# Expert feed-forward stage: the second bias and the routing weight moved off the tensor engine's output path, with the Scalar engine's schedule reordered

A Trainium2 kernel in raw Bass, reviewed for correctness before it was run.

## The reference

~~~python
import numpy as np
import jax
import jax.numpy as jnp
def _softmax(x, axis=-1):
    return jax.nn.softmax(x, axis=axis)
def _gelu(x):
    return jax.nn.gelu(x, approximate=True)
def _silu(x):
    return jax.nn.silu(x)
def _sigmoid(x):
    return jax.nn.sigmoid(x)
def _layernorm(x, axis=-1, eps=1e-05):
    m = jnp.mean(x, axis=axis, keepdims=True)
    v = jnp.var(x, axis=axis, keepdims=True)
    return (x - m) / jnp.sqrt(v + eps)
def _scatter_add(tgt, idx, src, axis=0):
    return tgt.at[idx].add(src)
def _segment_sum(src, seg, n):
    return jax.ops.segment_sum(src, seg, n)
kernel_name = 'mk_adaln_d2_jaxref_r4_48ee40'
def setup_inputs(seed: int=0):
    np.random.seed(seed)
    _w = jnp.asarray
    def _L0_attn_setup():
        import jax, jax.numpy as jnp
        import numpy as np
        B, N, C = (8, 1024, 256)
        key = jax.random.key(seed)
        k1, k2, k3 = jax.random.split(key, 3)
        x = jax.random.normal(k1, (B, N, C), dtype=jnp.float32)
        w_qkv = jax.random.normal(k2, (3 * C, C), dtype=jnp.float32) * C ** (-0.5)
        w_conv1 = jax.random.normal(k3, (C,), dtype=jnp.float32) * C ** (-0.5)
        return {'x': x, 'w_qkv': w_qkv, 'w_conv1': w_conv1}
    _L0_attn_in = _L0_attn_setup()
    def _L0_ffn_setup():
        import jax, jax.numpy as jnp
        import numpy as np
        CAP_FACTOR = 1.5
        key = jax.random.key(seed)
        ks = jax.random.split(key, 6)
        E, S, D, M = (48, 4, 256, 256)
        K = D // S
        x = jax.random.normal(ks[0], (4, 1024, D), dtype=jnp.float32)
        Wr = jax.random.normal(ks[1], (E, D), dtype=jnp.float32) * 0.02
        W1 = jax.random.normal(ks[2], (E, S, D, M), dtype=jnp.float32) * (1.0 / np.sqrt(D))
        b1 = jnp.zeros((E, S, M), dtype=jnp.float32)
        W2 = jax.random.normal(ks[3], (E, S, M, K), dtype=jnp.float32) * (1.0 / np.sqrt(M))
        b2 = jnp.zeros((E, S, K), dtype=jnp.float32)
        return {'x': x, 'Wr': Wr, 'W1': W1, 'b1': b1, 'W2': W2, 'b2': b2}
    _L0_ffn_in = _L0_ffn_setup()
    _L0_c = _w((lambda *s: np.random.randn(*s).astype(np.float32) * 0.05)(4, 256))
    _L0_wmod = _w((lambda *s: np.random.randn(*s).astype(np.float32) * 0.05)(256, 6 * 256) * 256 ** (-0.5))
    def _L1_attn_setup():
        import jax, jax.numpy as jnp
        import numpy as np
        B, N, D = (4, 1024, 256)
        H, DH = (16, 64)
        DFF = 1024
        M = 64
        EPS_KERN = 1e-06
        EPS_LN = 1e-06
        def _softmax_kernel_feats(data, proj, is_query):
            dn = 1.0 / jnp.sqrt(jnp.sqrt(jnp.float32(data.shape[-1])))
            ratio = 1.0 / jnp.sqrt(jnp.float32(proj.shape[0]))
            data_dash = jnp.einsum('bnhd,md->bnhm', data * dn, proj)
            diag = jnp.sum(jnp.square(data), axis=-1, keepdims=True) * (dn * dn) / 2.0
            if is_query:
                mx = jnp.max(data_dash, axis=-1, keepdims=True)
            else:
                mx = jnp.max(data_dash)
            return ratio * (jnp.exp(data_dash - diag - mx) + EPS_KERN)
        def _layernorm(x, g, b):
            mu = jnp.mean(x, axis=-1, keepdims=True)
            var = jnp.mean(jnp.square(x - mu), axis=-1, keepdims=True)
            return (x - mu) * jax.lax.rsqrt(var + EPS_LN) * g + b
        def _encoder_forward(x, Wq, Wk, Wv, Wo, proj, W1, b1, W2, b2, ln1_g, ln1_b, ln2_g, ln2_b):
            q = jnp.einsum('bnd,dhk->bnhk', x, Wq)
            k = jnp.einsum('bnd,dhk->bnhk', x, Wk)
            v = jnp.einsum('bnd,dhk->bnhk', x, Wv)
            qf = _softmax_kernel_feats(q, proj, True)
            kf = _softmax_kernel_feats(k, proj, False)
            kv = jnp.einsum('bnhm,bnhd->bhmd', kf, v)
            num = jnp.einsum('bnhm,bhmd->bnhd', qf, kv)
            den = jnp.einsum('bnhm,bhm->bnh', qf, jnp.sum(kf, axis=1))
            attn = num / den[..., None]
            attn_out = jnp.einsum('bnhd,hdo->bno', attn, Wo)
            out1 = _layernorm(x + attn_out, ln1_g, ln1_b)
            h = jax.nn.elu(out1 @ W1 + b1)
            ffn_out = h @ W2 + b2
            return _layernorm(out1 + ffn_out, ln2_g, ln2_b)
        key = jax.random.key(seed)
        ks = jax.random.split(key, 12)
        s = 0.02
        inp = {'x': jax.random.normal(ks[0], (B, N, D), jnp.float32), 'Wq': jax.random.normal(ks[1], (D, H, DH), jnp.float32) * s, 'Wk': jax.random.normal(ks[2], (D, H, DH), jnp.float32) * s, 'Wv': jax.random.normal(ks[3], (D, H, DH), jnp.float32) * s, 'Wo': jax.random.normal(ks[4], (H, DH, D), jnp.float32) * s, 'proj': jax.random.normal(ks[5], (M, DH), jnp.float32), 'W1': jax.random.normal(ks[6], (D, DFF), jnp.float32) * s, 'b1': jnp.zeros((DFF,), jnp.float32), 'W2': jax.random.normal(ks[7], (DFF, D), jnp.float32) * s, 'b2': jnp.zeros((D,), jnp.float32), 'ln1_g': jnp.ones((D,), jnp.float32), 'ln1_b': jnp.zeros((D,), jnp.float32), 'ln2_g': jnp.ones((D,), jnp.float32), 'ln2_b': jnp.zeros((D,), jnp.float32)}
        return inp
    _L1_attn_in = _L1_attn_setup()
    def _L1_ffn_setup():
        import jax, jax.numpy as jnp
        import numpy as np
        B, S, D_MODEL, D_FF = (4, 512, 256, 1024)
        def _quantum_transform(hidden, theta, w_real, w_imag):
            imag = w_imag * jnp.sin(theta + hidden * 0.1)
            quantum_phase = jnp.cos(theta) * w_real + jnp.sin(theta) * w_imag
            return hidden + quantum_phase * imag * 0.1
        key = jax.random.key(seed)
        ks = jax.random.split(key, 8)
        return {'x': jax.random.normal(ks[0], (B, S, D_MODEL), dtype=jnp.float32), 'W1': jax.random.normal(ks[1], (D_MODEL, D_FF), dtype=jnp.float32) * (1.0 / np.sqrt(D_MODEL)), 'b1': jnp.zeros((D_FF,), dtype=jnp.float32), 'quantum_phases': jax.random.normal(ks[2], (D_FF,), dtype=jnp.float32) * (2.0 * np.pi), 'quantum_weights_real': jax.random.normal(ks[3], (D_FF,), dtype=jnp.float32) * 0.1, 'quantum_weights_imag': jax.random.normal(ks[4], (D_FF,), dtype=jnp.float32) * 0.1, 'W2': jax.random.normal(ks[5], (D_FF, D_MODEL), dtype=jnp.float32) * (1.0 / np.sqrt(D_FF)), 'b2': jnp.zeros((D_MODEL,), dtype=jnp.float32)}
    _L1_ffn_in = _L1_ffn_setup()
    _L1_c = _w((lambda *s: np.random.randn(*s).astype(np.float32) * 0.05)(4, 256))
    _L1_wmod = _w((lambda *s: np.random.randn(*s).astype(np.float32) * 0.05)(256, 6 * 256) * 256 ** (-0.5))
    _d = {'L0_attn_x': _L0_attn_in['x'], 'L0_attn_w_qkv': _L0_attn_in['w_qkv'], 'L0_attn_w_conv1': _L0_attn_in['w_conv1'], 'L0_ffn_Wr': _L0_ffn_in['Wr'], 'L0_ffn_W1': _L0_ffn_in['W1'], 'L0_ffn_b1': _L0_ffn_in['b1'], 'L0_ffn_W2': _L0_ffn_in['W2'], 'L0_ffn_b2': _L0_ffn_in['b2'], 'L0_c': _L0_c, 'L0_wmod': _L0_wmod, 'L1_attn_Wq': _L1_attn_in['Wq'], 'L1_attn_Wk': _L1_attn_in['Wk'], 'L1_attn_Wv': _L1_attn_in['Wv'], 'L1_attn_Wo': _L1_attn_in['Wo'], 'L1_attn_proj': _L1_attn_in['proj'], 'L1_attn_W1': _L1_attn_in['W1'], 'L1_attn_b1': _L1_attn_in['b1'], 'L1_attn_W2': _L1_attn_in['W2'], 'L1_attn_b2': _L1_attn_in['b2'], 'L1_attn_ln1_g': _L1_attn_in['ln1_g'], 'L1_attn_ln1_b': _L1_attn_in['ln1_b'], 'L1_attn_ln2_g': _L1_attn_in['ln2_g'], 'L1_attn_ln2_b': _L1_attn_in['ln2_b'], 'L1_ffn_W1': _L1_ffn_in['W1'], 'L1_ffn_b1': _L1_ffn_in['b1'], 'L1_ffn_quantum_phases': _L1_ffn_in['quantum_phases'], 'L1_ffn_quantum_weights_real': _L1_ffn_in['quantum_weights_real'], 'L1_ffn_quantum_weights_imag': _L1_ffn_in['quantum_weights_imag'], 'L1_ffn_W2': _L1_ffn_in['W2'], 'L1_ffn_b2': _L1_ffn_in['b2'], 'L1_c': _L1_c, 'L1_wmod': _L1_wmod}
    _x0 = _d['L0_attn_x']
    _d['L0_attn_x'] = jax.random.normal(jax.random.fold_in(jax.random.key(seed), 1), (4, 1024, 256), dtype=_x0.dtype)
    del _x0
    return _d
def reference(L0_attn_x, L0_attn_w_qkv, L0_attn_w_conv1, L0_ffn_Wr, L0_ffn_W1, L0_ffn_b1, L0_ffn_W2, L0_ffn_b2, L0_c, L0_wmod, L1_attn_Wq, L1_attn_Wk, L1_attn_Wv, L1_attn_Wo, L1_attn_proj, L1_attn_W1, L1_attn_b1, L1_attn_W2, L1_attn_b2, L1_attn_ln1_g, L1_attn_ln1_b, L1_attn_ln2_g, L1_attn_ln2_b, L1_ffn_W1, L1_ffn_b1, L1_ffn_quantum_phases, L1_ffn_quantum_weights_real, L1_ffn_quantum_weights_imag, L1_ffn_W2, L1_ffn_b2, L1_c, L1_wmod):
    def _L0_attn_ref(x, w_qkv, w_conv1):
        import jax, jax.numpy as jnp
        import numpy as np
        B, N, C = (8, 1024, 256)
        b, n, c = x.shape
        scale = c ** (-0.5)
        qkv = jnp.einsum('bnc,dc->bnd', x, w_qkv)
        q = qkv[..., :c]
        k = qkv[..., c:2 * c]
        v = qkv[..., 2 * c:]
        agent = jnp.einsum('bnc,c->bn', q, w_conv1)
        agent_attn = jax.nn.softmax(jnp.einsum('bn,bnc->bc', agent * scale, k), axis=-1)
        agent_v = jax.nn.softmax(jnp.einsum('bc,bnc->bn', agent_attn, v), axis=-1)
        agent_v = jnp.einsum('bn,bnc->bc', agent_v, v)
        agent_tok = jax.nn.softmax(agent[:, :, None], axis=-1)
        return agent_tok * agent_v[:, None, :]
    def _L0_ffn_ref(x, Wr, W1, b1, W2, b2):
        import jax, jax.numpy as jnp
        import numpy as np
        CAP_FACTOR = 1.5
        orig_shape = x.shape
        D = x.shape[-1]
        E = Wr.shape[0]
        xf = x.reshape(-1, D)
        T = xf.shape[0]
        cap = int(CAP_FACTOR * T / E)
        logits = xf @ Wr.T
        vals, idx = jax.lax.top_k(logits.T, cap)
        w = jax.nn.softmax(vals, axis=-1)
        xg = xf[idx]
        h = jax.nn.gelu(jnp.einsum('ecd,esdm->ecsm', xg, W1) + b1[:, None], approximate=False)
        y = jnp.einsum('ecsm,esmk->ecsk', h, W2) + b2[:, None]
        y = y.reshape(E, cap, D) * w[..., None]
        out = jnp.zeros_like(xf).at[idx.reshape(-1)].add(y.reshape(-1, D))
        return out.reshape(orig_shape)
    def _L1_attn_ref(x, Wq, Wk, Wv, Wo, proj, W1, b1, W2, b2, ln1_g, ln1_b, ln2_g, ln2_b):
        import jax, jax.numpy as jnp
        import numpy as np
        B, N, D = (4, 1024, 256)
        H, DH = (16, 64)
        DFF = 1024
        M = 64
        EPS_KERN = 1e-06
        EPS_LN = 1e-06
        def _softmax_kernel_feats(data, proj, is_query):
            dn = 1.0 / jnp.sqrt(jnp.sqrt(jnp.float32(data.shape[-1])))
            ratio = 1.0 / jnp.sqrt(jnp.float32(proj.shape[0]))
            data_dash = jnp.einsum('bnhd,md->bnhm', data * dn, proj)
            diag = jnp.sum(jnp.square(data), axis=-1, keepdims=True) * (dn * dn) / 2.0
            if is_query:
                mx = jnp.max(data_dash, axis=-1, keepdims=True)
            else:
                mx = jnp.max(data_dash)
            return ratio * (jnp.exp(data_dash - diag - mx) + EPS_KERN)
        def _layernorm(x, g, b):
            mu = jnp.mean(x, axis=-1, keepdims=True)
            var = jnp.mean(jnp.square(x - mu), axis=-1, keepdims=True)
            return (x - mu) * jax.lax.rsqrt(var + EPS_LN) * g + b
        def _encoder_forward(x, Wq, Wk, Wv, Wo, proj, W1, b1, W2, b2, ln1_g, ln1_b, ln2_g, ln2_b):
            q = jnp.einsum('bnd,dhk->bnhk', x, Wq)
            k = jnp.einsum('bnd,dhk->bnhk', x, Wk)
            v = jnp.einsum('bnd,dhk->bnhk', x, Wv)
            qf = _softmax_kernel_feats(q, proj, True)
            kf = _softmax_kernel_feats(k, proj, False)
            kv = jnp.einsum('bnhm,bnhd->bhmd', kf, v)
            num = jnp.einsum('bnhm,bhmd->bnhd', qf, kv)
            den = jnp.einsum('bnhm,bhm->bnh', qf, jnp.sum(kf, axis=1))
            attn = num / den[..., None]
            attn_out = jnp.einsum('bnhd,hdo->bno', attn, Wo)
            out1 = _layernorm(x + attn_out, ln1_g, ln1_b)
            h = jax.nn.elu(out1 @ W1 + b1)
            ffn_out = h @ W2 + b2
            return _layernorm(out1 + ffn_out, ln2_g, ln2_b)
        return _encoder_forward(x, Wq, Wk, Wv, Wo, proj, W1, b1, W2, b2, ln1_g, ln1_b, ln2_g, ln2_b)
    def _L1_ffn_ref(x, W1, b1, quantum_phases, quantum_weights_real, quantum_weights_imag, W2, b2):
        import jax, jax.numpy as jnp
        import numpy as np
        B, S, D_MODEL, D_FF = (4, 512, 256, 1024)
        def _quantum_transform(hidden, theta, w_real, w_imag):
            imag = w_imag * jnp.sin(theta + hidden * 0.1)
            quantum_phase = jnp.cos(theta) * w_real + jnp.sin(theta) * w_imag
            return hidden + quantum_phase * imag * 0.1
        hidden = jnp.einsum('bsd,df->bsf', x, W1) + b1
        q = _quantum_transform(hidden, quantum_phases, quantum_weights_real, quantum_weights_imag)
        act = jax.nn.relu(q)
        return jnp.einsum('bsf,fd->bsd', act, W2) + b2
    x = L0_attn_x
    mod = (_silu(L0_c) @ L0_wmod).reshape(L0_c.shape[0], 6, 1, -1)
    sa, ca, ga, sb, cb, gb = (mod[:, 0], mod[:, 1], mod[:, 2], mod[:, 3], mod[:, 4], mod[:, 5])
    ga = (2 * (ga >= 0) - 1) * jnp.maximum(jnp.abs(ga), 0.25)
    gb = (2 * (gb >= 0) - 1) * jnp.maximum(jnp.abs(gb), 0.25)
    h = _layernorm(x, axis=-1) * (1 + ca) + sa
    x = x + ga * _L0_attn_ref(h, L0_attn_w_qkv, L0_attn_w_conv1)
    h = _layernorm(x, axis=-1) * (1 + cb) + sb
    x = x + gb * _L0_ffn_ref(h, L0_ffn_Wr, L0_ffn_W1, L0_ffn_b1, L0_ffn_W2, L0_ffn_b2)
    mod = (_silu(L1_c) @ L1_wmod).reshape(L1_c.shape[0], 6, 1, -1)
    sa, ca, ga, sb, cb, gb = (mod[:, 0], mod[:, 1], mod[:, 2], mod[:, 3], mod[:, 4], mod[:, 5])
    ga = (2 * (ga >= 0) - 1) * jnp.maximum(jnp.abs(ga), 0.25)
    gb = (2 * (gb >= 0) - 1) * jnp.maximum(jnp.abs(gb), 0.25)
    h = _layernorm(x, axis=-1) * (1 + ca) + sa
    x = x + ga * _L1_attn_ref(h, L1_attn_Wq, L1_attn_Wk, L1_attn_Wv, L1_attn_Wo, L1_attn_proj, L1_attn_W1, L1_attn_b1, L1_attn_W2, L1_attn_b2, L1_attn_ln1_g, L1_attn_ln1_b, L1_attn_ln2_g, L1_attn_ln2_b)
    h = _layernorm(x, axis=-1) * (1 + cb) + sb
    x = x + gb * _L1_ffn_ref(h, L1_ffn_W1, L1_ffn_b1, L1_ffn_quantum_phases, L1_ffn_quantum_weights_real, L1_ffn_quantum_weights_imag, L1_ffn_W2, L1_ffn_b2)
    return x
_drawn_inputs = setup_inputs
def setup_inputs(seed=0):
    import zlib
    import numpy as np
    out = dict(_drawn_inputs(seed))
    spreads = {'L0_ffn_b1': (0.0, 0.8),
     'L0_ffn_b2': (0.0, 2.0),
     'L1_attn_b1': (0.0, 1.594),
     'L1_attn_b2': (0.0, 0.352),
     'L1_attn_ln1_g': (1.0, 0.567),
     'L1_attn_ln1_b': (0.0, 0.355),
     'L1_attn_ln2_g': (1.0, 0.6),
     'L1_attn_ln2_b': (0.0, 0.333),
     'L1_ffn_b1': (0.0, 0.48),
     'L1_ffn_b2': (0.0, 0.322)}
    factors = {'L0_ffn_Wr': 8.0,
     'L0_ffn_W1': 8.0,
     'L0_ffn_W2': 8.0,
     'L1_attn_Wq': 64.0,
     'L1_attn_Wk': 8.0,
     'L1_attn_Wv': 6.716,
     'L1_attn_Wo': 6.695,
     'L1_attn_proj': 64.0,
     'L1_ffn_quantum_phases': 64.0,
     'L1_ffn_quantum_weights_real': 64.0,
     'L1_ffn_quantum_weights_imag': 64.0,
     'L1_attn_W1': 2.704}
    for name, (base, spread) in spreads.items():
        noise = np.random.default_rng([zlib.crc32(name.encode()), seed]).standard_normal(out[name].shape)
        drawn = base * np.exp(spread * noise) if base else spread * noise
        out[name] = jnp.asarray(drawn.astype(out[name].dtype))
    for name, factor in factors.items():
        out[name] = (out[name] * factor).astype(out[name].dtype)
    return out
~~~

## The kernel before

This version passed the check below.

Parts that the change does not touch are left out, as marked.

~~~python
from contextlib import ExitStack
import concourse.bass as bass
from concourse import mybir
ALU = mybir.AluOpType
ACT = mybir.ActivationFunctionType
AX = mybir.AxisListType
F32 = mybir.dt.float32
F32R = mybir.dt.float32r
U32 = mybir.dt.uint32
P = 128
B, N, D = 4, 1024, 256
T = B * N
NT = T // P
TB = N // P
KD = D // P
G = 4
GT = G * P
NG = NT // G
E, S, M = 48, 4, 256
KS = D // S
CAP = int(1.5 * T / E)
H, DH, MF = 16, 64, 64
HD = H * DH
CH = HD // P
DFF = 1024
CF = DFF // P
LN_EPS = 1e-5
ENC_EPS = 1e-6
KERN_EPS = 1e-6
DN = float(DH) ** -0.25
GATE_MIN = 0.25
SA, CA, GA, SB, CB, GB = range(6)
PI2_HI, PI2_LO = 6.28125, 0.0019353071795864769
ROUND = 12582912.0
LOWEST = -3.0e38
class Steps:
    def __init__(self, eng, sem, base=0):
        self.eng, self.sem, self.base, self.n = eng, sem, base, 0
    def start(self, base):
# ... lines 40 to 43 left out
    def sync(self):
        self.eng.wait_ge(self.sem, self.base + self.n)
    def __call__(self, ins):
        self.mark(ins)
        self.sync()
def batches(eng, body):
    with eng.Fori(0, B - 1) as b:
        body(b, False)
    body(B - 1, True)
def wait_apart(eng, sem, value, passed):
    eng.wait_ge(sem, value)
    eng.sem_inc(passed, 1)
class Maker:
    def __init__(self, nc, ctx):
        self.nc, self.ctx, self.signals = nc, ctx, []
    def sb(self, name, shape, dt=F32):
        return self.ctx.enter_context(self.nc.sbuf_tensor(name, shape, dt))
    def ps(self, name, shape, dt=F32):
        return self.ctx.enter_context(self.nc.psum_tensor(name, shape, dt))
    def sem(self, name):
        handle = self.nc.alloc_semaphore(name=name)
# ... lines 65 to 70 left out
def layer_norm_stats(v, mv_spare, st, mv, var, tiles, x_tile, eps, var_ready):
# ... lines 72 to 77 left out
    v.sync()
    v.eng.tensor_scalar(var[:, 0:tiles], mv[:, 0:tiles, 1], eps, None, ALU.add).then_inc(var_ready, 1)
def rsqrt_rows(pool, rstd, var, minus_half, tiles, rstd_ready):
    pool.tensor_tensor(rstd[:, 0:tiles], var[:, 0:tiles], minus_half[:, 0:tiles], ALU.pow).then_inc(rstd_ready, 1)
def setup(nc, mk, g, a):
    with ExitStack() as ctx:
# ... lines 84 to 101 left out
        with nc.Block() as block:
            @block.sync
            def _(sp):
# ... lines 105 to 109 left out
                for l in range(2):
                    sp.wait_ge(rows_done, l + 1)
                    sp.dma_start(g.mod_dram[l], rows[:, l].rearrange("b s d -> b (s d)")).then_inc(rows_out, 16)
                    if l == 0:
                        sp.wait_ge(rows_out, 16)
                        sp.dma_start(g.modb[:], g.mod_dram[0].partition_broadcast(P)).then_inc(g.modb_in, 16)
                sp.wait_ge(rows_out, 32)
                sp.wait_ge(x_in, 16)
            @block.scalar
            def _(act):
                act.dma_start(g.wqkv[:], a["L0_attn_w_qkv"].rearrange("(j p) c -> p j c", p=P)).then_inc(w_in, 16)
                act.dma_start(g.wconv[:], a["L0_attn_w_conv1"].rearrange("(j p) -> p j", p=P),
                              allow_slow_non_contiguous=True).then_inc(w_in, 16)
                act.wait_ge(c_in, 32)
                act.activation(c_exp[:], c_rows[:], ACT.Exp, scale=-1.0).then_inc(exp_done, 1)
                act.wait_ge(w_in, 32)
            @block.gpsimd
            def _(pool):
# ... lines 128 to 177 left out
def agent_attention(nc, mk, g):
    with ExitStack() as ctx:
# ... lines 180 to 212 left out
        with nc.Block() as block:
            @block.vector
            def _(dve):
# ... lines 216 to 233 left out
                def body(b, last):
# ... lines 235 to 243 left out
                    dve.wait_ge(mix_done, b + 1)
                    dve.tensor_scalar(masked[:, 1], masked[:, 0], float(D) ** -0.5, None, ALU.mult).then_inc(masked_ready, 1)
                    assert last or v.n == per, v.n
                dve.sem_inc(mix_done, 1)
# ... lines 248 to 262 left out
            def _(act):
                act.wait_ge(w_done, 1)
                act.activation(wkT[:], w_ps[:, 0, :].rearrange("p (k d) -> p k d", k=KD), ACT.Copy).then_inc(w_copied, 1)
                act.activation(wvT[:], w_ps[:, 1, :].rearrange("p (k d) -> p k d", k=KD), ACT.Copy).then_inc(w_copied, 1)
            @block.tensor
            def _(pe):
# ... lines 269 to 298 left out
        with nc.Block() as block:
# ... lines 300 to 376 left out
            def _(pe):
# ... lines 378 to 395 left out
                pe.transpose(tiny_ps[0:B, 128:256], peak[:], g.ident[:]).then_inc(row_max, 1)
                pe.wait_ge(peak_ready, 1)
                pe.matmul(tiny_ps[:, 256:256 + B], g.ones[0:B, :], peak_diag[:], start=True, stop=True).then_inc(peak_done, 1)
                pe.wait_ge(neg_ready, 1)
                pe.wait_ge(sums_done, 1)
                pe.matmul(tiny_ps[:, 260:260 + B], g.ones[:], part_sum[:], start=True, stop=True)
                with pe.Fori(0, B) as b:
                    pe.wait_ge(masked2, b + 1)
                    for j in range(TB):
                        last = pe.matmul(mix_ps[0:B, bass.ds(b, 1), :], masked[:, 0, j, :], h[:, bass.ds(b * TB + j, 1), :],
                                         start=(j == 0), stop=(j == TB - 1))
                    last.then_inc(mix2, 1)
                pe.wait_ge(sums_done, 2)
                mixT_of(mix, mixT2_done)
                pe.wait_ge(spread2_done, 1)
                for b in range(B):
                    for k in range(KD):
                        last = pe.matmul(wide_ps[:, b, :], mixT_b[:, k, b, :], wvT[:, k, :],
                                         start=(k == 0), stop=(k == KD - 1))
                last.then_inc(value_done, 1)
RING = 8
TOP = 8
def expert_choice(nc, mk, g, a):
    HALF = T // 2
    LOW = 64
    ROWS = LOW + E
    with ExitStack() as ctx:
        t = Maker(nc, ctx)
        w1 = t.sb("w1", [P, RING, S, KD, M])
        w2 = t.sb("w2", [P, RING, S, KD, KS])
        b2_row = t.sb("b2_row", [1, RING, D])
        b1T = t.sb("b1T", [P, E * S, KD])
        index = t.sb("index", [P, E], U32)
        weight = t.sb("weight", [P, E])
        h_dram = nc.dram_tensor("h_dram", (T, D), F32, kind="Internal").ap()
        sum_dram = nc.dram_tensor("sum_dram", (T, D), F32, kind="Internal").ap()
        w_in = [mk.sem(f"w_in{q}") for q in range(RING)]
        mod = g.modb[:].rearrange("p b (s d) -> p b s d", s=6)
        def load_expert(eng, e, q):
            eng.dma_start(w1[:, q], a["L0_ffn_W1"][bass.ds(e, 1)].rearrange("a s (p k) m -> p (a s) k m", k=KD)).then_inc(w_in[q], 16)
            eng.dma_start(w2[:, q], a["L0_ffn_W2"][bass.ds(e, 1)].rearrange("a s (p k) n -> p (a s) k n", k=KD)).then_inc(w_in[q], 16)
            eng.dma_start(b2_row[:, q, :], a["L0_ffn_b2"][bass.ds(e, 1)].rearrange("a s n -> a (s n)")).then_inc(w_in[q], 16)
        with ExitStack() as c2:
            r = Maker(nc, c2)
            logits = r.sb("logits", [ROWS, HALF])
            with ExitStack() as c3:
                t = Maker(nc, c3)
                hg = t.sb("hg", [P, 2, G, D])
                hT = t.sb("hT", [P, 2, KD, GT])
                wr = t.sb("wr", [E, D])
                wrT = t.sb("wrT", [P, KD, E])
                b1_rows = t.sb("b1_rows", [2 * E, 2, M])
                zero = t.sb("zero", [P, 2048])
                st, mv, var, rstd = (t.sb("st1", [P, G, 6]), t.sb("mv1", [P, G, 2]), t.sb("var1", [P, G]),
                                     t.sb("rstd1", [P, G]))
                tp = t.ps("tp1", [P, 2, KD, GT])
                lp = t.ps("lp1", [P, 2, GT])
                own, var_ready, rstd_ready, h_ready = (mk.sem("ec_dve"), mk.sem("ec_var"), mk.sem("ec_rstd"),
                                                       mk.sem("ec_h"))
                turned, hT_ready, logits_done, logits_out = (mk.sem("ec_turned"), mk.sem("ec_hT"), mk.sem("ec_logits"),
                                                             mk.sem("ec_logits_out"))
                normalised = mk.sem("ec_normalised")
                h_out = [mk.sem("ec_h_out0"), mk.sem("ec_h_out1")]
                small_in, zeroed, zero_out, wrT_done, wrT_copied = (mk.sem("ec_small_in"), mk.sem("ec_zeroed"),
                                                                    mk.sem("ec_zero_out"), mk.sem("ec_wrT"),
                                                                    mk.sem("ec_wrT_copied"))
                with nc.Block() as block:
                    @block.sync
                    def _(sp):
                        with sp.Fori(0, B) as b:
                            for k in range(2):
                                sp.wait_ge(h_ready, 2 * b + k + 1)
# ... lines 468 to 472 left out
                    def _(act):
# ... lines 474 to 478 left out
                        act.wait_ge(wrT_done, 1)
                        act.activation(wrT[:], lp[:, 0, 0:KD * E].rearrange("p (k e) -> p k e", k=KD), ACT.Copy).then_inc(wrT_copied, 1)
                        act.activation(b1T[:].rearrange("p (i r) k -> p k i r", i=2),
                                       tp[:, 1, 0, 0:2 * 2 * 2 * E].rearrange("p (k i r) -> p k i r", k=KD, i=2),
                                       ACT.Copy).then_inc(wrT_copied, 1)
                        for half in range(2):
                            with act.Fori(0, B // 2) as i:
                                for k in range(2):
                                    n = 2 * i + k + half * NG // 2
                                    act.wait_ge(turned, n + 1 + 2)
                                    act.activation(hT[:, k], tp[:, k], ACT.Copy).then_inc(hT_ready, 1)
                                    act.wait_ge(logits_done, n + 1)
                                    rows = slice(LOW * half, LOW * half + E)
                                    act.activation(logits[rows, bass.ds((2 * i + k) * GT, GT)], lp[rows, k, :],
                                                   ACT.Copy).then_inc(logits_out, 1)
                        act.wait_ge(zero_out, 64)
                    @block.gpsimd
# ... lines 496 to 551 left out
            with ExitStack() as c3:
# ... lines 553 to 565 left out
                with nc.Block() as block:
# ... lines 567 to 576 left out
                    def _(dve):
# ... lines 578 to 584 left out
                        v(dve.tensor_copy(at_f[:], at[:]))
                        v(dve.tensor_scalar(at_f[LOW:ROWS, :], at_f[LOW:ROWS, :], float(HALF), None, ALU.add))
                        dve.sem_inc(found, 1)
                        dve.wait_ge(ranked, 1)
# ... lines 589 to 600 left out
                        v(dve.tensor_tensor(best[:], best[:], take[:], ALU.subtract))
                        dve.sem_inc(expd, 1)
                        dve.wait_ge(summed, 1)
                        v(dve.reciprocal(take[:], sum_ps[:, 0:E]))
                        v(dve.tensor_tensor(weight[:], best[:], take[:], ALU.mult))
                    @block.scalar
                    def _(act):
                        act.wait_ge(expd, 1)
                        act.activation(best[:], best[:], ACT.Exp).then_inc(expd_done, 1)
                    @block.tensor
                    def _(pe):
                        pe.wait_ge(found, 1)
                        pe.transpose(rank_ps[:, 0:ROWS], top[:], g.ident[0:ROWS, 0:ROWS])
                        pe.transpose(rank_ps[:, ROWS:2 * ROWS], at_f[:], g.ident[0:ROWS, 0:ROWS]).then_inc(ranked, 1)
                        pe.wait_ge(copied, 1)
                        pe.wait_ge(row0, 2)
                        pe.matmul(peak_ps[:, 0:E], rank0[:], both[:, 0, 0:E], start=True, stop=True)
                        pe.matmul(peak_ps[:, E:2 * E], rank0[:], both[:, 0, LOW:ROWS], start=True, stop=True)
                        pe.matmul(low_ps[:, 0:E], g.flip[:], both[:, 0, LOW:ROWS], start=True, stop=True)
                        pe.matmul(low_ps[:, E:2 * E], g.flip[:], both[:, 1, LOW:ROWS], start=True, stop=True).then_inc(lowered, 1)
                        pe.wait_ge(expd_done, 1)
                        pe.matmul(sum_ps[:, 0:E], g.ones[:], best[:], start=True, stop=True).then_inc(summed, 1)
        with ExitStack() as c2:
            t = Maker(nc, c2)
            XG = 8
            slot = t.sb("slot", [P, XG, 1], U32)
            xg = t.sb("xg", [P, XG, D])
            xT = t.sb("xT", [P, 2, KD, P])
            pre = t.sb("pre", [P, 2, S * KD, P])
            act_h = t.sb("act_h", [P, 2, S * KD, P])
            y = t.sb("y", [P, 2, D])
            x_ps = t.ps("x_ps", [P, 2, 512])
            h_ps = t.ps("h_ps", [P, 2, S * KD, P])
            y_ps = t.ps("y_ps", [P, 2, 512])
            xg_in = [mk.sem(f"xg_in{q}") for q in range(XG)]
            slot_set, turned, xT_ready, up_done, biased, gelu_done, down_done, y_ready, added = (
                mk.sem("slot_set"), mk.sem("xg_turned"), mk.sem("xT_ready"), mk.sem("up_done"), mk.sem("biased"),
                mk.sem("gelu_done"), mk.sem("down_done"), mk.sem("y_ready"), mk.sem("added"))
            carried, y_free = mk.sem("pool_carried"), mk.sem("y_free")
            LAST = E // RING - 1
            def bodies(eng, body):
                with eng.Fori(0, LAST) as i:
                    for q in range(RING):
                        body(i * RING + q, q, False)
                for q in range(RING):
                    body(LAST * RING + q, q, True)
            with nc.Block() as block:
                @block.sync
                def _(sp):
                    with sp.Fori(0, LAST) as i:
                        for q in range(RING):
                            e = i * RING + q
                            sp.wait_ge(down_done, e + 1)
                            load_expert(sp, e + RING, q)
                @block.gpsimd
                def _(pool):
                    def carry_wait(n):
                        pool.wait_ge(carried, n + 1)
                        pool.tensor_tensor(g.pool_spare[:], g.minus_half[:, 0:1], g.minus_half[:, 0:1],
                                           ALU.add).then_inc(carried, 1)
                    def gather(e, q, n):
                        pool.tensor_copy(slot[:, q], index[:, bass.ds(e, 1)]).then_inc(slot_set, 1)
                        pool.wait_ge(slot_set, e + 1)
                        carry_wait(n)
                        pool.indirect_dma_start(out=xg[:, q, :], out_offset=None, in_=h_dram,
                                                in_offset=bass.IndirectOffsetOnAxis(ap=slot[:, q], axis=0)).then_inc(xg_in[q], 16)
                    pool.sem_inc(carried, 1)
                    pool.sem_inc(y_free, 2)
                    pool.sem_inc(turned, 1)
                    for e in range(XG - 1):
                        gather(e, e, e)
                    def body(e, q, last):
                        pool.wait_ge(y_ready, e + 1)
                        carry_wait(XG - 1 + 2 * e - (max(0, q + XG - 1 - RING) if last else 0))
                        pool.indirect_dma_start(out=sum_dram, out_offset=bass.IndirectOffsetOnAxis(ap=slot[:, q % XG], axis=0),
                                                in_=y[:, q % 2, :], in_offset=None, compute_op=ALU.add).then_inc(added, 16)
                        if not last or q + XG - 1 < RING:
                            pool.wait_ge(turned, e + 1)
                            gather(e + XG - 1, (q + XG - 1) % XG, XG + 2 * e)
                        pool.wait_ge(added, 16 * (e + 1))
                        pool.sem_inc(y_free, 1)
                    bodies(pool, body)
                    pool.wait_ge(added, 16 * E)
                @block.scalar
                def _(act):
                    def x_copy(e, q):
                        act.wait_ge(turned, e + 2)
                        act.activation(xT[:, q % 2], x_ps[:, q % 2, 0:D].rearrange("p (k n) -> p k n", k=KD), ACT.Copy).then_inc(xT_ready, 1)
                    x_copy(0, 0)
                    def body(e, q, last):
                        if not last or q + 1 < RING:
                            x_copy(e + 1, q + 1)
                        act.wait_ge(biased, e + 1)
                        act.activation(act_h[:, q % 2], pre[:, q % 2], ACT.Gelu).then_inc(gelu_done, 1)
                    bodies(act, body)
                @block.vector
                def _(dve):
                    def bias(e, q):
                        dve.wait_ge(up_done, e + 1)
                        dve.tensor_tensor(pre[:, q % 2], h_ps[:, q % 2],
                                          b1T[:, bass.ds(e * S, S), :].rearrange("p s k -> p (s k)").unsqueeze(2)
                                          .to_broadcast([P, S * KD, P]), ALU.add).then_inc(biased, 1)
                    bias(0, 0)
                    def body(e, q, last):
                        if not last or q + 1 < RING:
                            bias(e + 1, q + 1)
                        dve.wait_ge(down_done, e + 1)
                        dve.wait_ge(y_free, e + 1)
                        dve.tensor_scalar(y[:, q % 2, :], y_ps[:, q % 2, 0:D], weight[:, bass.ds(e, 1)], None,
                                          ALU.mult).then_inc(y_ready, 1)
                    bodies(dve, body)
                @block.tensor
                def _(pe):
                    def turn(e, q):
                        pe.wait_ge(xg_in[q % XG], 16 * (q // XG + 1) + (e - q) * (16 // XG))
                        for k in range(KD):
                            last = pe.transpose(x_ps[:, q % 2, k * P:(k + 1) * P], xg[:, q % XG, k::KD], g.ident[:])
                        last.then_inc(turned, 1)
                    def up(e, q):
                        pe.wait_ge(w_in[q], 48 + (e - q) * (48 // RING))
                        pe.wait_ge(xT_ready, e + 1)
                        for s in range(S):
                            for c in range(KD):
                                for k in range(KD):
                                    last = pe.matmul(h_ps[:, q % 2, s * KD + c, :], w1[:, q, s, k, c::KD], xT[:, q % 2, k, :],
                                                     start=(k == 0), stop=(k == KD - 1))
                        last.then_inc(up_done, 1)
                    def down(e, q):
                        pe.wait_ge(gelu_done, e + 1)
                        pe.matmul(y_ps[:, q % 2, 0:D], g.ones[0:1, :], b2_row[:, q, :], start=True, stop=False)
                        for s in range(S):
                            cols = slice(s * KS, (s + 1) * KS)
                            for c in range(KD):
                                last = pe.matmul(y_ps[:, q % 2, cols], act_h[:, q % 2, s * KD + c, :], w2[:, q, s, c, :],
                                                 start=False, stop=(s == S - 1 and c == KD - 1))
                        last.then_inc(down_done, 1)
                    turn(0, 0)
                    up(0, 0)
                    turn(1, 1)
                    def body(e, q, last):
                        if not last or q + 1 < RING:
                            up(e + 1, (q + 1) % RING)
                        if not last or q + 2 < RING:
                            turn(e + 2, (q + 2) % RING)
                        down(e, q)
                    bodies(pe, body)
        with ExitStack() as c2:
            t = Maker(nc, c2)
            PARTS = 4
            part = t.sb("part", [P, PARTS, G, D])
            part_in = [mk.sem(f"part_in{i}") for i in range(PARTS)]
            used, own = mk.sem("part_used"), mk.sem("part_dve")
            with nc.Block() as block:
                @block.sync
                def _(sp):
                    sp.sem_inc(used, PARTS)
                    with sp.Fori(0, NG // PARTS) as r:
                        for i in range(PARTS):
                            n = r * PARTS + i
                            sp.wait_ge(used, n + 1)
                            sp.dma_start(part[:, i], sum_dram[bass.ds(n * GT, GT), :]
                                         .rearrange("(t p) d -> p t d", p=P)).then_inc(part_in[i], 16)
                @block.vector
                def _(dve):
                    with dve.Fori(0, NG // PARTS) as r:
# ... lines 766 to 773 left out
class Heads:
    USES = KD + CH
    SQ = 4
# ... lines 777 to 791 left out
    def load(self, sp, w):
        sp.dma_start(self.raw.rearrange("p (k n) -> p k n", k=KD), w.rearrange("(k p) h d -> p k (h d)", p=P)).then_inc(self.w_in, 16)
    def start_act(self, act):
        act.sem_inc(self.free, 2)
        act.sem_inc(self.diag_copied, 1)
        act.sem_inc(self.diag_done, 1)
        act.wait_ge(self.w_in, 16)
        act.activation(self.flat(self.w[0]), self.raw, ACT.Copy).then_inc(self.w_high, 1)
    def copy(self, act, n, k):
        uses = n * self.USES
        for c in range(KD):
            act.wait_ge(self.full, uses + c + 1)
            act.activation(self.turned[0][:, c, :], self.ring[:, c, :], ACT.Copy).then_inc(self.turned_high, 1)
        for c in range(CH):
            act.wait_ge(self.full, uses + KD + c + 1)
            act.activation(self.scaled[:, c, :], self.ring[:, c % 2, :], ACT.Copy, scale=DN)
            act.wait_ge(self.diag_done, n * CH + max(c - self.SQ + 1, 0) + 1)
            act.activation(self.squares[:, c % self.SQ, :], self.ring[:, c % 2, :], ACT.Square, scale=DN).then_inc(self.free, 1)
    def copy_diag(self, act, n, k):
        act.wait_ge(self.diag_done, (n + 1) * CH + 1)
        act.activation(self.half_diag[:, k].rearrange("p j h -> p (j h)"), self.diag_ps[:, 0:G * H], ACT.Copy).then_inc(self.diag_copied, 1)
    def weights_low(self, dve):
        dve.wait_ge(self.w_high, 1)
# ... lines 815 to 820 left out
    def diag(self, pe, n, c, half_heads):
# ... lines 822 to 827 left out
        last.then_inc(self.diag_done, 1)
    def project(self, pe, n, rows, ident, half_heads, before=None):
        uses = n * self.USES
        def take(i):
# ... lines 832 to 857 left out
def performer(nc, mk, g, a):
    USES = Heads.USES
    with ExitStack() as ctx:
        t = Maker(nc, ctx)
        h_dram = nc.dram_tensor("h1_dram", (T, D), F32, kind="Internal").ap()
        y_dram = nc.dram_tensor("y1_dram", (T, D), F32, kind="Internal").ap()
# ... lines 864 to 870 left out
        with ExitStack() as c1:
# ... lines 872 to 877 left out
            with ExitStack() as c2:
                t = Maker(nc, c2)
                RING = 4
# ... lines 881 to 899 left out
                TURNS = NG // RING
                def groups(eng, body):
                    with eng.Fori(0, TURNS - 1) as r:
                        for i in range(RING):
# ... lines 904 to 906 left out
                with nc.Block() as block:
                    @block.sync
                    def _(sp):
                        for k in range(2):
                            sp.dma_start(proj2[:, k, :], a["L1_attn_proj"]).then_inc(proj_in, 16)
                        sp.dma_start(g.modb[:], g.mod_dram[1].partition_broadcast(P)).then_inc(mod_in, 16)
                        heads.load(sp, a["L1_attn_Wk"])
                        sp.dma_start(wv[:], a["L1_attn_Wv"].rearrange("(k p) h d -> p k (h d)", p=P)).then_inc(wide_in, 16)
# ... lines 915 to 924 left out
                    def _(pool):
# ... lines 926 to 928 left out
                        def keys(n):
                            pool.wait_ge(carried, n + 1)
                            pool.wait_ge(peak_part, n + 1)
                            pool.tensor_tensor(g.pool_spare[:], tile_peak[:], tile_peak[:], ALU.add).then_inc(carried, 1)
                            pool.partition_all_reduce(g.pool_max[:], tile_peak[:], P, bass.bass_isa.ReduceOp.max).then_inc(peak_all, 1)
                        pool.sem_inc(carried, 1)
# ... lines 935 to 944 left out
                    def _(dve):
# ... lines 946 to 990 left out
                        def refer(v, n, k, b):
# ... lines 992 to 995 left out
                            else:
                                v(dve.tensor_copy(neg_peak[:], so_far))
                                v(dve.tensor_tensor(so_far, so_far, g.pool_max[:], ALU.max))
                                v(dve.tensor_tensor(ratio[:], neg_peak[:], so_far, ALU.subtract))
                            dve.tensor_scalar(neg_peak[:], so_far, -1.0, None, ALU.mult).then_inc(neg_ready, 1)
                        def add_sums(v, n, k, b, ref=None):
                            for c in range(CH):
                                if c == 2 and ref:
# ... lines 1004 to 1027 left out
                        PREP, SHIFT, SUMS = 3 * G + 1, 2 * G + 1, 2 * CH
# ... lines 1029 to 1104 left out
            with ExitStack() as c2:
# ... lines 1106 to 1120 left out
                with nc.Block() as block:
# ... lines 1122 to 1162 left out
                    def _(act):
                        act.wait_ge(alpha_in, 1)
                        act.activation(alpha[:], alpha[:], ACT.Exp).then_inc(alpha_done, 1)
                        with act.Fori(0, B) as b:
                            act.wait_ge(turned, b + 1)
                            act.activation(sumsT[:, 0:CH // 2], big_ps[:, 0:CH // 2], ACT.Copy).then_inc(turned_out, 1)
                            act.wait_ge(kv_done, b + 1)
                            act.activation(kv[0:DH, :, 0:MF], kv_ps[0:DH, :, 0:MF], ACT.Copy).then_inc(kv_ready, 1)
                            act.activation(kv[DH:P, :, MF:P], kv_ps[DH:P, :, MF:P], ACT.Copy).then_inc(kv_ready, 1)
                            act.wait_ge(out_done, b + 1)
                            act.activation(kv_out[:, bass.ds(b, 1), 0:CH // 2, :].rearrange("p a c n -> p (a c n)"),
                                           big_ps[:, 0:CH // 2].rearrange("p c k n -> p (c k n)"), ACT.Copy).then_inc(out_copied, 1)
                    @block.tensor
                    def _(pe):
# ... lines 1177 to 1200 left out
        with ExitStack() as c2:
# ... lines 1202 to 1222 left out
            with nc.Block() as block:
                @block.sync
                def _(sp):
# ... lines 1226 to 1229 left out
                    load(1, 1)
                    sp.dma_start(ln2_b[:, 0, :], a["L1_attn_ln2_b"].partition_broadcast(P)).then_inc(ln2_b_in, 16)
                    def body(b, last):
                        for k in range(2):
# ... lines 1234 to 1263 left out
                def _(dve):
# ... lines 1265 to 1267 left out
                    PER = 6
# ... lines 1269 to 1314 left out
                def _(act):
# ... lines 1316 to 1325 left out
                    def body(b, last):
                        for j in range(TB):
# ... lines 1328 to 1332 left out
                            act.wait_ge(turned, n + 1 + 2)
                            act.activation(qnT[:, j % 2], turn_ps[:], ACT.Copy).then_inc(turned_out, 1)
                            if not last or j + 2 < TB:
                                exp(n + 2, j)
# ... lines 1337 to 1383 left out
RINGS = 6
TURNS = KD
USES = TURNS + CF
HALVES = 2 * G
PAIRS = G // 2
# ... lines 1389 to 1394 left out
class Ffn:
    WORK = 4
# ... lines 1397 to 1421 left out
    def weights_high_part(self, act):
        act.wait_ge(self.weights_in, 32)
        act.activation(self.w1[0][:], self.raw1(), ACT.Copy).then_inc(self.weights_high, 1)
    def weights_low_part(self, dve):
        dve.wait_ge(self.weights_high, 1)
# ... lines 1427 to 1451 left out
    def back_down(self, pe, n, h):
# ... lines 1453 to 1460 left out
        if j % 2 == 1 and part == 1:
            last.then_inc(self.down_done, 1)
    def tensor_program(self, pe, rows, ident):
        self.turn(pe, 0, rows(0), ident)
# ... lines 1465 to 1476 left out
    def hidden_free(self, dve, m):
        if m >= 2 * CF and m % CF == 0:
            dve.wait_ge(self.down_done, PAIRS * (m // CF - 1))
def elu_ffn(nc, mk, g, a, y_dram):
    with ExitStack() as ctx:
# ... lines 1482 to 1497 left out
        with nc.Block() as block:
# ... lines 1499 to 1511 left out
            def _(act):
                act.dma_start(b1[:], columns(a["L1_attn_b1"]), allow_slow_non_contiguous=True).then_inc(b1_in, 16)
                for i, name in enumerate(("ln1_g", "ln1_b")):
                    act.dma_start(ln1_col[:, i, :], columns(a[f"L1_attn_{name}"]), allow_slow_non_contiguous=True).then_inc(b1_in, 16)
                for i, name in enumerate(("ln1_g", "ln1_b", "b2", "ln2_g")):
                    act.dma_start(vec[:, i, :], a[f"L1_attn_{name}"].partition_broadcast(P)).then_inc(small_in, 16)
                def normalise(n):
                    act.wait_ge(f.shift_ready, n + 1)
# ... lines 1520 to 1523 left out
                def turned_high(n):
                    for i in range(KD):
                        act.wait_ge(f.full, use_of(n, i) + 1)
                        act.activation(f.rowsT[0][:, i, :], f.slot(use_of(n, i)), ACT.Copy,
                                       scale=ln1_col[:, 0, i:i + 1]).then_inc(f.turn_high, 1)
                def chunk(m):
                    u = chunk_use(m)
# ... lines 1531 to 1584 left out
            def _(dve):
# ... lines 1586 to 1604 left out
                def add_base(n, p):
                    dve.wait_ge(base_ready, n + 1)
                    dve.wait_ge(f.down_done, PAIRS * n + p + 1)
                    v.sync()
                    v(dve.tensor_tensor(f.back[:, 2 * p:2 * p + 2, :], f.down[:, p], base[:, n % 2, 2 * p:2 * p + 2, :], ALU.add))
# ... lines 1610 to 1612 left out
                def out_stats(n):
# ... lines 1614 to 1617 left out
                    v.sync()
                    dve.tensor_scalar(var2[:], mv2[:, :, 1], ENC_EPS, None, ALU.add).then_inc(out_var, 1)
                def finish(n):
                    b = n // 2
# ... lines 1622 to 1674 left out
def wave_ffn(nc, mk, g, a, out):
    TURN = 1.0 / (2.0 * 3.141592653589793)
    FULL = 6.283184
    STEP = 0.1 * TURN
    with ExitStack() as ctx:
# ... lines 1680 to 1695 left out
        with nc.Block() as block:
            @block.sync
            def _(sp):
                sp.dma_start(f.raw1(), a["L1_ffn_W1"].rearrange("(k p) n -> p k n", p=P)).then_inc(f.weights_in, 16)
                sp.dma_start(f.w2[:], a["L1_ffn_W2"].rearrange("(c p) n -> p c n", p=P)).then_inc(f.weights_in, 16)
                sp.dma_start(b2[:, 0, :], a["L1_ffn_b2"].partition_broadcast(P)).then_inc(b2_in, 16)
                rows = out.rearrange("b (t p) d -> p (b t) d", p=P)
                for n in range(NG):
# ... lines 1704 to 1707 left out
            def _(act):
                columns_of = g.mod_dram[1].rearrange("b (s k p) -> s k p b", s=6, k=KD)
                for k in range(KD):
                    act.dma_start(gain_col[:, k, :], columns_of[CB, k], allow_slow_non_contiguous=True).then_inc(shift_in, 16)
                    act.dma_start(shift_col[:, k, :], columns_of[SB, k], allow_slow_non_contiguous=True).then_inc(shift_in, 16)
                for i, name in ((B1, "b1"), (THETA, "quantum_phases"), (W_RE, "quantum_weights_real"), (W_IM, "quantum_weights_imag")):
                    act.dma_start(vec[:, i, :], columns(a[f"L1_ffn_{name}"]), allow_slow_non_contiguous=True).then_inc(small_in, 16)
                def normalise(n):
                    act.wait_ge(f.shift_ready, n + 1)
# ... lines 1717 to 1722 left out
                def turned_high(n):
                    for i in range(KD):
                        act.wait_ge(f.full, use_of(n, i) + 1)
                        act.activation(f.rowsT[0][:, i, :], f.slot(use_of(n, i)), ACT.Copy,
                                       scale=gain_col[:, i, n // 2:n // 2 + 1]).then_inc(f.turn_high, 1)
                def turn(m):
                    act.wait_ge(f.full, chunk_use(m) + 1)
# ... lines 1730 to 1744 left out
                act.activation(vec[:, SINE, :], part[:, 0, :], ACT.Sin, scale=FULL)
                act.activation(vec[:, COSINE, :], part[:, 1, :], ACT.Sin, scale=FULL).then_inc(sines, 1)
                act.wait_ge(consts, 1)
                for n in range(NG):
# ... lines 1749 to 1778 left out
            def _(dve):
# ... lines 1780 to 1806 left out
                def add_to_x(n, p):
                    dve.wait_ge(f.down_done, PAIRS * n + p + 1)
                    v(dve.tensor_tensor(f.back[:, 2 * p:2 * p + 2, :], f.down[:, p],
                                        mod[:, n // 2:n // 2 + 1, GB, :].to_broadcast([P, 2, D]), ALU.mult))
# ... lines 1811 to 1879 left out
def program(nc, a, out):
    with ExitStack() as ctx:
# ... lines 1882 to 1888 left out
        g.mod_dram = nc.dram_tensor("mod_dram", (2, B, 6 * D), F32, kind="Internal").ap()
# ... lines 1890 to 1898 left out
_INS = ["L0_attn_x", "L0_attn_w_qkv", "L0_attn_w_conv1", "L0_ffn_Wr", "L0_ffn_W1", "L0_ffn_b1", "L0_ffn_W2", "L0_ffn_b2",
# ... lines 1900 to 1903 left out
def kernel(**inputs):
# ... lines 1905 to 1910 left out
    for name in _INS:
        a = _np.ascontiguousarray(inputs[name])
        arrays[f"in_{name}_dram"] = a
        args[name] = nc.dram_tensor(f"in_{name}_dram", a.shape, _mybir.dt.from_np(a.dtype), kind="ExternalInput").ap()
    out = nc.dram_tensor("out_0_dram", (B, N, D), F32, kind="ExternalOutput").ap()
# ... lines 1916 to 1919 left out
~~~

## The change

The change takes the rank-one bias matmul out of the expert down-projection. `b2` is loaded replicated over all partitions, and the Vector engine adds it while it evacuates PSUM into `biased_y`. The Scalar engine then applies the per-row routing weight and writes `y` for the scatter-add. The Scalar engine also runs its `xT` copies one expert further ahead, so that PE finds the next operand ready, and ring slots are released on the new `y_biased` signal.

~~~diff
--- before.py
+++ after.py
@@ -422,9 +422,9 @@
     with ExitStack() as ctx:
         t = Maker(nc, ctx)
         w1 = t.sb("w1", [P, RING, S, KD, M])
         w2 = t.sb("w2", [P, RING, S, KD, KS])
-        b2_row = t.sb("b2_row", [1, RING, D])
+        b2_rows = t.sb("b2_rows", [P, RING, D])
         b1T = t.sb("b1T", [P, E * S, KD])
         index = t.sb("index", [P, E], U32)
         weight = t.sb("weight", [P, E])
         h_dram = nc.dram_tensor("h_dram", (T, D), F32, kind="Internal").ap()
@@ -433,9 +433,9 @@
         mod = g.modb[:].rearrange("p b (s d) -> p b s d", s=6)
         def load_expert(eng, e, q):
             eng.dma_start(w1[:, q], a["L0_ffn_W1"][bass.ds(e, 1)].rearrange("a s (p k) m -> p (a s) k m", k=KD)).then_inc(w_in[q], 16)
             eng.dma_start(w2[:, q], a["L0_ffn_W2"][bass.ds(e, 1)].rearrange("a s (p k) n -> p (a s) k n", k=KD)).then_inc(w_in[q], 16)
-            eng.dma_start(b2_row[:, q, :], a["L0_ffn_b2"][bass.ds(e, 1)].rearrange("a s n -> a (s n)")).then_inc(w_in[q], 16)
+            eng.dma_start(b2_rows[:, q, :], a["L0_ffn_b2"][bass.ds(e, 1)].rearrange("a s n -> (a s n)").partition_broadcast(P)).then_inc(w_in[q], 16)
         with ExitStack() as c2:
             r = Maker(nc, c2)
             logits = r.sb("logits", [ROWS, HALF])
             with ExitStack() as c3:
@@ -627,17 +627,17 @@
             xg = t.sb("xg", [P, XG, D])
             xT = t.sb("xT", [P, 2, KD, P])
             pre = t.sb("pre", [P, 2, S * KD, P])
             act_h = t.sb("act_h", [P, 2, S * KD, P])
-            y = t.sb("y", [P, 2, D])
+            y, biased_y = t.sb("y", [P, 2, D]), t.sb("biased_y", [P, 2, D])
             x_ps = t.ps("x_ps", [P, 2, 512])
             h_ps = t.ps("h_ps", [P, 2, S * KD, P])
             y_ps = t.ps("y_ps", [P, 2, 512])
             xg_in = [mk.sem(f"xg_in{q}") for q in range(XG)]
             slot_set, turned, xT_ready, up_done, biased, gelu_done, down_done, y_ready, added = (
                 mk.sem("slot_set"), mk.sem("xg_turned"), mk.sem("xT_ready"), mk.sem("up_done"), mk.sem("biased"),
                 mk.sem("gelu_done"), mk.sem("down_done"), mk.sem("y_ready"), mk.sem("added"))
-            carried, y_free = mk.sem("pool_carried"), mk.sem("y_free")
+            carried, y_free, y_biased = mk.sem("pool_carried"), mk.sem("y_free"), mk.sem("y_biased")
             LAST = E // RING - 1
             def bodies(eng, body):
                 with eng.Fori(0, LAST) as i:
                     for q in range(RING):
@@ -649,9 +649,9 @@
                 def _(sp):
                     with sp.Fori(0, LAST) as i:
                         for q in range(RING):
                             e = i * RING + q
-                            sp.wait_ge(down_done, e + 1)
+                            sp.wait_ge(y_biased, e + 1)
                             load_expert(sp, e + RING, q)
                 @block.gpsimd
                 def _(pool):
                     def carry_wait(n):
@@ -669,9 +669,9 @@
                     pool.sem_inc(turned, 1)
                     for e in range(XG - 1):
                         gather(e, e, e)
                     def body(e, q, last):
-                        pool.wait_ge(y_ready, e + 1)
+                        pool.wait_ge(y_ready, e + 1 + 2)
                         carry_wait(XG - 1 + 2 * e - (max(0, q + XG - 1 - RING) if last else 0))
                         pool.indirect_dma_start(out=sum_dram, out_offset=bass.IndirectOffsetOnAxis(ap=slot[:, q % XG], axis=0),
                                                 in_=y[:, q % 2, :], in_offset=None, compute_op=ALU.add).then_inc(added, 16)
                         if not last or q + XG - 1 < RING:
@@ -685,14 +685,19 @@
                 def _(act):
                     def x_copy(e, q):
                         act.wait_ge(turned, e + 2)
                         act.activation(xT[:, q % 2], x_ps[:, q % 2, 0:D].rearrange("p (k n) -> p k n", k=KD), ACT.Copy).then_inc(xT_ready, 1)
+                    act.sem_inc(y_ready, 2)
                     x_copy(0, 0)
+                    x_copy(1, 1)
                     def body(e, q, last):
-                        if not last or q + 1 < RING:
-                            x_copy(e + 1, q + 1)
                         act.wait_ge(biased, e + 1)
                         act.activation(act_h[:, q % 2], pre[:, q % 2], ACT.Gelu).then_inc(gelu_done, 1)
+                        if not last or q + 2 < RING:
+                            x_copy(e + 2, q)
+                        act.wait_ge(y_biased, e + 1)
+                        act.wait_ge(y_free, e + 1)
+                        act.activation(y[:, q % 2, :], biased_y[:, q % 2, :], ACT.Copy, scale=weight[:, bass.ds(e, 1)]).then_inc(y_ready, 1)
                     bodies(act, body)
                 @block.vector
                 def _(dve):
                     def bias(e, q):
@@ -704,11 +709,10 @@
                     def body(e, q, last):
                         if not last or q + 1 < RING:
                             bias(e + 1, q + 1)
                         dve.wait_ge(down_done, e + 1)
-                        dve.wait_ge(y_free, e + 1)
-                        dve.tensor_scalar(y[:, q % 2, :], y_ps[:, q % 2, 0:D], weight[:, bass.ds(e, 1)], None,
-                                          ALU.mult).then_inc(y_ready, 1)
+                        dve.wait_ge(y_ready, e + 1)
+                        dve.tensor_tensor(biased_y[:, q % 2, :], y_ps[:, q % 2, 0:D], b2_rows[:, q, :], ALU.add).then_inc(y_biased, 1)
                     bodies(dve, body)
                 @block.tensor
                 def _(pe):
                     def turn(e, q):
@@ -726,14 +730,13 @@
                                                      start=(k == 0), stop=(k == KD - 1))
                         last.then_inc(up_done, 1)
                     def down(e, q):
                         pe.wait_ge(gelu_done, e + 1)
-                        pe.matmul(y_ps[:, q % 2, 0:D], g.ones[0:1, :], b2_row[:, q, :], start=True, stop=False)
                         for s in range(S):
                             cols = slice(s * KS, (s + 1) * KS)
                             for c in range(KD):
                                 last = pe.matmul(y_ps[:, q % 2, cols], act_h[:, q % 2, s * KD + c, :], w2[:, q, s, c, :],
-                                                 start=False, stop=(s == S - 1 and c == KD - 1))
+                                                 start=(c == 0), stop=(c == KD - 1))
                         last.then_inc(down_done, 1)
                     turn(0, 0)
                     up(0, 0)
                     turn(1, 1)
~~~

## The check

The check is the build for the chip, then a run in the instruction-level simulator with its race detector on. The run must end, and the outputs must be finite and agree with the reference within bounds. The ways it can end:

A. it passes
B. a data race: two accesses to the same memory (SBUF, PSUM or DRAM) that nothing orders, a PSUM bank conflict among them
C. a semaphore race: a wait that different increments can meet, or an increment or clear that is not ordered with a wait and can change what the wait sees
D. deadlock or hang: instructions wait on each other for ever, whether the build finds the cycle, the simulator stops, or the run times out
E. NaN or inf turns up in an output or on the way
F. wrong values: finite, but they differ from the reference by more than the check allows
G. a read of memory that was never written or still holds another tile's data, or an access out of bounds
H. the build refuses the kernel: no space, an operand or instruction that the hardware rules do not allow, or a check of the builder such as low-precision accumulation
I. the chip stops the program with an error

## The review, before the run

**`y_ready` counts.** Only ACT increments it: `act.sem_inc(y_ready, 2)`, then one per expert. After `y(e)` it holds e+3.
- Pool waits for `e + 1 + 2`, so `y(e)` is written before the scatter reads it.
- DVE waits for `e + 1`, so `y(e-2)` is done and `biased_y[:, q % 2, :]` has been read. For e = 0 and 1 the preload of 2 satisfies the wait.
- After 48 experts it ends at 50, and pool's last wait is for 50.

**`y` reuse.** `act.wait_ge(y_free, e + 1)` with a preload of 2 means scatters 0 to e-2 have landed. Pool increments `y_free` only after `pool.wait_ge(added, 16 * (e + 1))`. Safe.

**`b2_rows`.** The reader moved from PE to DVE, and DVE never waits on `w_in`. The order still holds: PE's `up(e)` waits for the full 48 (three DMAs of 16), and then `down(e)` raises `down_done`, which DVE awaits. For the refill, SP waits `y_biased >= e + 1`. That covers the DVE add, and through `down_done` also `up(e)` and `down(e)`, so w1, w2 and b2 in slot q are all free. Keeping `down_done` here would have raced; the change replaced it.

**`y_ps`.** Each 64-column slice is now its own group, with `start=(c == 0)`. A start clears written-bits over the whole bank (the Trainium skill, "PSUM — Partial Sum Buffer"), but never data. Slice s has finished both of its matmuls before s+1 starts, so no open sum is lost. `h_ps` already packs four such groups per bank. For reuse, `down(e)` waits on `gelu(e)`, which ACT issues after its `y_biased >= e` wait. The add of e-2 is therefore finished.

**`xT` and `x_ps`.** `x_copy(e + 2, q)` overwrites the `xT` parity read by `up(e)`. ACT has already passed `biased >= e + 1`, and `bias(e)` waited for `up_done`. `turn(e+2)` overwrites the `x_ps` half read by `x_copy(e)`, and it follows `up(e+1)`, which waits `xT_ready >= e + 2`. The `turned` wait becomes e+4, which is pool's 1 plus turns 0 to e+2. `turn(e+3)` cannot precede it, because `up(e+2)` needs that very copy.

**Tail trips.** In the last eight, copies run while `q + 2 < RING`, so the final one is expert 47. With the two prologue copies that makes 48, matching PE's turns.

**Deadlock.**
- ACT body e needs `turn(e+2)`, which follows `up(e+1)`, fed by the copy made in ACT body e-1 or the prologue.
- `down(e)` needs `gelu(e)`, issued earlier in the same ACT body.
- DVE first needs `up(e+1)`, then `down(e)`, then `y(e-2)`.
- `y_free` needs scatter e-2, and its gather needs only `turn(e-3)`.
- Every edge leads to earlier work, so there is no cycle.

**`pre` and `act_h`.** `bias(e+1)` follows `down_done` for e-1, so that GELU has read `pre`. `gelu(e)` follows `bias(e)`, which DVE issues after waiting for `down(e-2)`. Safe.

**`weight`.** It was written by DVE in an earlier Block under `v(...)` and is now read by ACT. The Block boundary that already orders `index` for pool orders it too.

**Space.** `b2_row` on one partition already reserved 8 KiB per partition, so replication costs nothing. `biased_y` adds 2 KiB. The visible expert tiles come to about 120 KiB. Residual x and `modb` would add about 56 KiB, below the roughly 208 KiB usable. PSUM stays at eight banks.

**Layout and numerics.** Column s·64+k matches the flattened `b2[e, s, k]`. `(down + b2) * w` is the reference formula. `ACT.Copy` with a per-partition `scale` is already used in `turned_high`.

**Least trust.** Two operand forms go a little beyond the visible precedent: `scale=weight[:, bass.ds(e, 1)]`, a register-addressed scale pointer on ACT, and `partition_broadcast` on a register-offset DRAM slice. DVE already took the same dynamic pointer. Other dynamic slices already pass through `rearrange` and `to_broadcast`. A refusal is possible but unlikely. One more semaphore is a smaller risk.

Chances: A 86%, B 4%, C 2%, D 2%, E 0.5%, F 1.5%, G 0.5%, H 3%, I 0.5%.
Forecast: A.

## The result

The version passed the check. It also gave the right result on a Trainium2 chip.

## Which parts matter

Each of these was run through the same check:

- the change without its part at lines 689 to 710 (from `x_copy(0, 0)`) of the kernel before: deadlocked ("DeadlockException: Deadlock detected! / simulate(): machine quiescent with 38 timeline(s) still parked — deadlock: /   core 0 I-12531: parked on SemWait { wait: SyncWait { sync_type: semaphore, id: 152, ant_name: Some("y_biased"), wait_mode: sem_ge_reg, wait_value: None, wait_reg: Some("SP_tmp_1582") }, receive_overhead_ns: 0 }")

## Why

**The hand-over of `y`.** The path from PSUM to the scatter now has three engines: DVE adds, ACT scales, pool scatters. One semaphore, `y_ready`, orders ACT's hand-over to pool and ACT's release of `biased_y` back to DVE. ACT is the only engine that raises it, once by `act.sem_inc(y_ready, 2)` and then once per expert, so it holds e+3 after `y(e)`.
- Pool waits `e + 1 + 2`, which is exactly `y(e)`.
- DVE waits `e + 1`, which is `y(e-2)`, the last reader of that half of `biased_y`.
- Had pool kept `e + 1`, the preload of 2 would have let the first two scatters go before ACT wrote `y` (not run).

**The new signal `y_biased`.** SP waits `sp.wait_ge(y_biased, e + 1)` before it refills slot q. ACT waits for the same value before it reads `biased_y`. The only increment is on DVE's add.

The run without the part at lines 689 to 710 shows this dependence. That part holds both the ACT and the DVE rewrite. Without it, SP's wait stays in its loop, and no instruction raises `y_biased`. SP therefore parks on it, as the tool message reports. The message names 38 parked timelines and prints only this one; the others are not shown.

**The ring slot.** `b2_rows` is now read by DVE, later than PE's last read of w1 and w2. The release moved with that last reader. Had it stayed on `down_done`, the refill of `b2_rows[:, q, :]` would have had no order against the add (not run). On the load side DVE has no wait on `w_in`. The chain is `up(e)`, which waits for 48 per ring turn, then `down(e)`, then `down_done`.

**The PSUM groups.** The old bias matmul opened the whole 256-column range with `start=True`, and the others added to it. Now each 64-column slice opens itself with `start=(c == 0)` and closes at c = 1 before the next slice starts. A start clears the written-bits of the whole bank but no data (the Trainium skill, "PSUM — Partial Sum Buffer"), so finished slices keep their sums. On the chip, two slips would have given wrong sums (neither run): putting c in the outer loop, or leaving `start=False` after the bias matmul went.

**The copies run two ahead.** `x_copy(e + 2, q)` overwrites the half of `xT` that `up(e)` read. It comes after `act.wait_ge(biased, e + 1)`, and `bias(e)` waited for `up_done`. Its own wait needs `turn(e+2)`. On PE that stands after `up(e+1)` and before `down(e)`, and `up(e+1)` waits for the copy made one ACT body earlier (for e = 0, in the prologue) and for weights whose slot the add of an earlier expert released. So ACT's new wait on `y_biased`, which needs `down(e)`, comes after everything PE needs from ACT to reach `down(e)`. Two prologue copies and 46 in the bodies make 48.

**Reuse of `y`.** The wait on `y_free` moved from DVE to ACT along with the write of `y`. With the preload of 2 it means that scatters up to e-2 have landed.

**What the evidence does not settle.** The one partial run puts back two engines' old programs at once, so it shows only that the new waits and the new increment belong together. No run tests the release point, the start flags or the offset of 2 alone. The first load of the eight slots lies in lines left out.

## On a chip

The version gave the right result on a Trainium2 chip, so the operand forms and the numbers held there. ScalarE evaluates GELU from a fitted table (the Trainium skill, "ScalarE: Activation LUTs"). One right run does not cover every timing; the ordering rests on the waits in the code.

## The review in hindsight

The forecast was right. What decided it was the count of `y_ready` ("After `y(e)` it holds e+3") checked against both waits, together with the trace of the ring release: "Keeping `down_done` here would have raced; the change replaced it." That second step also identifies `y_biased` as the signal on which the slot refill hangs. The partial run agrees: without the DVE add that raises it, SP parks there.

The deadlock list placed the waits it named behind earlier work, including `turn(e+2)` after `up(e+1)` on PE, which is where the earlier copies could have closed a cycle. It left out PE's wait on `w_in` and SP's on `y_biased`, which also lead back to earlier experts. The place given least trust, the register-addressed scale pointer on ACT and the broadcast of a dynamic DRAM slice, turned out to be accepted by the build. That doubt was stated as small and cost nothing.

The claim that `down_done` would have raced is sound by the code but was not run.

## What to carry to other kernels

When a step moves to another engine, move the release of its buffers to the new last reader, and check that every wait on a new semaphore has its increment in the same change; the partial run here parked on exactly such a wait. When a semaphore is preloaded, recompute every waiter's threshold from the preload and the engine that raises it. When the matmul that opened a PSUM group is removed, give each remaining group its own start, and finish one group before another starts in the same bank, because a start clears the written-bits of the whole bank on the quadrants it writes.
